# Moving the normalised-input transpose and the attention score chain one sub-step earlier, with a re-cut prologue schedule

A Trainium2 kernel in raw Bass, reviewed for correctness before it was run.

## The reference

~~~python
import numpy as np
import jax
import jax.numpy as jnp
def _softmax(x, axis=-1):
    return jax.nn.softmax(x, axis=axis)
def _gelu(x):
    return jax.nn.gelu(x, approximate=True)
def _silu(x):
    return jax.nn.silu(x)
def _sigmoid(x):
    return jax.nn.sigmoid(x)
def _layernorm(x, axis=-1, eps=1e-05):
    m = jnp.mean(x, axis=axis, keepdims=True)
    v = jnp.var(x, axis=axis, keepdims=True)
    return (x - m) / jnp.sqrt(v + eps)
def _scatter_add(tgt, idx, src, axis=0):
    return tgt.at[idx].add(src)
def _segment_sum(src, seg, n):
    return jax.ops.segment_sum(src, seg, n)
kernel_name = 'mk_xattn_ffn_d1_seqx_r8_015368'
def setup_inputs(seed: int=0):
    np.random.seed(seed)
    _w = jnp.asarray
    def _rec_inputs():
        import jax
        import jax.numpy as jnp
        _rk = jax.random.key(seed)
        x = 7.22e-05 + 1 * jax.random.normal(jax.random.fold_in(_rk, 1), (16, 256, 128), jnp.float32)
        _lenS = 256 - jax.random.randint(jax.random.fold_in(_rk, 7), (16,), 0, max(1, 256 // 4) + 1, jnp.int32)
        _lenS2 = 64 - jax.random.randint(jax.random.fold_in(_rk, 8), (16,), 0, max(1, 64 // 4) + 1, jnp.int32)
        _ctx_768P = jax.random.normal(jax.random.fold_in(_rk, 11), (16, 16, 96), jnp.float32)
        _ctx_768c = jax.random.dirichlet(jax.random.fold_in(_rk, 511), 0.3 * jnp.ones((16,), jnp.float32), (16, 64))
        _ctx_768t = jnp.einsum('bsk,bkd->bsd', _ctx_768c, _ctx_768P)
        _ctx_768t = _ctx_768t * jax.lax.rsqrt(jnp.mean(jnp.square(_ctx_768t)) + 1e-12) * 0.953939
        ctx_768 = 2.09791e-05 + 1.00001 * (_ctx_768t + 0.3 * jax.random.normal(jax.random.fold_in(_rk, 611), (16, 64, 96), jnp.float32))
        return (x, ctx_768)
    x, ctx_768 = _rec_inputs()
    def _L0_xattn_setup():
        import jax, jax.numpy as jnp
        import numpy as np
        HEADS = 8
        DIM_HEAD = 64
        SCALE = DIM_HEAD ** (-0.5)
        key = jax.random.key(seed)
        ks = jax.random.split(key, 7)
        b, n, m = (4, 256, 128)
        qd, cd, inner = (128, 96, HEADS * DIM_HEAD)
        s = lambda fan_in: 1.0 / np.sqrt(fan_in)
        return {'x': jax.random.normal(ks[0], (b, n, qd), jnp.float32), 'context': jax.random.normal(ks[1], (b, m, cd), jnp.float32), 'Wq': jax.random.normal(ks[2], (qd, inner), jnp.float32) * s(qd), 'Wk': jax.random.normal(ks[3], (cd, inner), jnp.float32) * s(cd), 'Wv': jax.random.normal(ks[4], (cd, inner), jnp.float32) * s(cd), 'Wout': jax.random.normal(ks[5], (inner, qd), jnp.float32) * s(inner), 'bout': jax.random.normal(ks[6], (qd,), jnp.float32) * 0.01}
    _L0_xattn_all = _L0_xattn_setup()
    _L0_xattn_in = {k: v for k, v in _L0_xattn_all.items() if k in ('Wq', 'Wk', 'Wv', 'Wout', 'bout')}
    del _L0_xattn_all
    def _L0_ffn_setup():
        import jax, jax.numpy as jnp
        import numpy as np
        B, S, D = (2, 256, 128)
        M = 256
        E = 8
        TOP_K = 2
        key = jax.random.key(seed)
        ks = jax.random.split(key, 5)
        std = 0.02
        return {'residual': jax.random.normal(ks[0], (B, S, D), jnp.float32), 'W_router': jax.random.normal(ks[1], (D, E), jnp.float32) * std, 'W_gate': jax.random.normal(ks[2], (E, D, M), jnp.float32) * std, 'b_gate': jnp.zeros((E, M), jnp.float32), 'W_up': jax.random.normal(ks[3], (E, D, M), jnp.float32) * std, 'b_up': jnp.zeros((E, M), jnp.float32), 'W_out': jax.random.normal(ks[4], (E, M, D), jnp.float32) * std, 'b_out': jnp.zeros((E, D), jnp.float32)}
    _L0_ffn_all = _L0_ffn_setup()
    _L0_ffn_in = {k: v for k, v in _L0_ffn_all.items() if k in ('W_router', 'W_gate', 'b_gate', 'W_up', 'b_up', 'W_out', 'b_out')}
    del _L0_ffn_all
    return {'x': x, 'ctx_768': ctx_768, 'L0_xattn_Wq': _L0_xattn_in['Wq'], 'L0_xattn_Wk': _L0_xattn_in['Wk'], 'L0_xattn_Wv': _L0_xattn_in['Wv'], 'L0_xattn_Wout': _L0_xattn_in['Wout'], 'L0_xattn_bout': _L0_xattn_in['bout'], 'L0_ffn_W_router': _L0_ffn_in['W_router'], 'L0_ffn_W_gate': _L0_ffn_in['W_gate'], 'L0_ffn_b_gate': _L0_ffn_in['b_gate'], 'L0_ffn_W_up': _L0_ffn_in['W_up'], 'L0_ffn_b_up': _L0_ffn_in['b_up'], 'L0_ffn_W_out': _L0_ffn_in['W_out'], 'L0_ffn_b_out': _L0_ffn_in['b_out']}
def reference(x, ctx_768, L0_xattn_Wq, L0_xattn_Wk, L0_xattn_Wv, L0_xattn_Wout, L0_xattn_bout, L0_ffn_W_router, L0_ffn_W_gate, L0_ffn_b_gate, L0_ffn_W_up, L0_ffn_b_up, L0_ffn_W_out, L0_ffn_b_out):
    import jax
    import jax.numpy as jnp
    def _L0_xattn_ref(x, context, Wq, Wk, Wv, Wout, bout):
        import jax, jax.numpy as jnp
        import numpy as np
        HEADS = 8
        DIM_HEAD = 64
        SCALE = DIM_HEAD ** (-0.5)
        b, n, _ = x.shape
        m = context.shape[1]
        q = (x @ Wq).reshape(b, n, HEADS, DIM_HEAD)
        k = (context @ Wk).reshape(b, m, HEADS, DIM_HEAD)
        v = (context @ Wv).reshape(b, m, HEADS, DIM_HEAD)
        sim = jnp.einsum('bihd,bjhd->bhij', q, k) * SCALE
        attn = jax.nn.softmax(sim, axis=-1)
        out = jnp.einsum('bhij,bjhd->bihd', attn, v).reshape(b, n, HEADS * DIM_HEAD)
        return out @ Wout + bout
    def _L0_ffn_ref(residual, W_router, W_gate, b_gate, W_up, b_up, W_out, b_out):
        import jax, jax.numpy as jnp
        import numpy as np
        B, S, D = (2, 256, 128)
        M = 256
        E = 8
        TOP_K = 2
        router_logits = jnp.einsum('bsd,de->bse', residual, W_router)
        router_probs = jax.nn.softmax(router_logits, axis=-1)
        top_k_probs, top_k_idx = jax.lax.top_k(router_probs, TOP_K)
        top_k_probs = top_k_probs / (jnp.sum(top_k_probs, -1, keepdims=True) + 1e-08)
        one_hot = jax.nn.one_hot(top_k_idx, E, dtype=residual.dtype)
        expert_weights = jnp.einsum('bsk,bske->bse', top_k_probs, one_hot)
        gate = jax.nn.silu(jnp.einsum('bsd,edm->ebsm', residual, W_gate) + b_gate[:, None, None, :])
        up = jnp.einsum('bsd,edm->ebsm', residual, W_up) + b_up[:, None, None, :]
        hidden = gate * up
        expert_out = jnp.einsum('ebsm,emd->ebsd', hidden, W_out) + b_out[:, None, None, :]
        output = jnp.einsum('bse,ebsd->bsd', expert_weights, expert_out)
        return output
    x = x + _L0_xattn_ref(_layernorm(x, axis=-1), ctx_768, L0_xattn_Wq, L0_xattn_Wk, L0_xattn_Wv, L0_xattn_Wout, L0_xattn_bout)
    x = x + _L0_ffn_ref(_layernorm(x, axis=-1), L0_ffn_W_router, L0_ffn_W_gate, L0_ffn_b_gate, L0_ffn_W_up, L0_ffn_b_up, L0_ffn_W_out, L0_ffn_b_out)
    return x
_drawn_inputs = setup_inputs
def setup_inputs(seed=0):
    import zlib
    import numpy as np
    out = dict(_drawn_inputs(seed))
    spreads = {'L0_ffn_b_gate': (0.0, 0.8), 'L0_ffn_b_up': (0.0, 0.8), 'L0_ffn_b_out': (0.0, 0.56)}
    factors = {'L0_xattn_bout': 4.985, 'L0_ffn_W_gate': 8.0, 'L0_ffn_W_up': 8.0, 'L0_ffn_W_out': 8.0}
    for name, (base, spread) in spreads.items():
        noise = np.random.default_rng([zlib.crc32(name.encode()), seed]).standard_normal(out[name].shape)
        drawn = base * np.exp(spread * noise) if base else spread * noise
        out[name] = jnp.asarray(drawn.astype(out[name].dtype))
    for name, factor in factors.items():
        out[name] = (out[name] * factor).astype(out[name].dtype)
    return out
~~~

## The kernel before

This version passed the check below.

Parts that the change does not touch are left out, as marked.

~~~python
from contextlib import ExitStack
import concourse.bass as bass
from concourse import mybir
F32 = mybir.dt.float32
F32R = mybir.dt.float32r
U32 = mybir.dt.uint32
ALU = mybir.AluOpType
ACT = mybir.ActivationFunctionType
AX_X = mybir.AxisListType.X
P = 128
EPS = 1e-5
NORM_EPS = 1e-8
def xattn_moe_kernel(nc, x, ctx_in, Wq, Wk, Wv, Wout, bout, Wr, Wg, bg, Wu, bu, Wo, bo, out):
    NB, SEQ, D = x.shape
    _, J, CD = ctx_in.shape
    INNER = Wq.shape[1]
    DH = 64
    H = INNER // DH
    HP = H // 2
    E, _, M = Wg.shape
    MC = M // P
    TOK = 512
    KT = TOK // P
    BT = TOK // SEQ
    NT = NB * SEQ // TOK
    CH = E * MC
    HB = H // 2
    SCALE = DH ** -0.5
    LAG = 3
    WB_PARTS = ((0, 1), (1, 4), (4, 8))
    NHB = 4
    PAIR = 2 * BT * J
# ... lines 33 to 35 left out
    ctxT_dram = [nc.dram_tensor(f"ctxT_{n}_scratch", (CD, (NT + 1) * BT * J), F32, kind="Internal").ap() for n in ("hi", "lo")]
    w_dram = nc.dram_tensor("expert_weights_scratch", (E, TOK), F32, kind="Internal").ap()
    with ExitStack() as stack:
        def sb(name, shape, dt=F32):
            return stack.enter_context(nc.sbuf_tensor(name, shape, dt))
        def sem(name):
            return stack.enter_context(nc.semaphore(name))
# ... lines 43 to 127 left out
        def bank(name):
            return stack.enter_context(nc.psum_tensor(name, [P, 512], F32))
        gate_ps = [bank("gate_ps0"), bank("gate_ps1")]
        up_ps = [bank("up_ps0"), bank("up_ps1")]
        y_ps = bank("y_ps")
        T_ps = bank("T_ps")
        S_ps = bank("S_ps")
        O_ps = bank("O_ps")
        names = (
            "x_loaded wq_loaded wk_loaded wv_loaded wout_loaded ctx_loaded small_loaded ffn_w_loaded bo_loaded ident_ready prep_T wqT_read wkT_read wvT_read "
            "prep_ctx_T prep_ctx_hi prep_ctx_lo ctxc_lo_done prep_fold prep_fold_hi prep_fold_lo ctxT_saved ctxc_loaded bgu_T bgu_ready "
            "w_hi_ready w_lo_ready wr_hi_ready wr_ready bo_hi_ready bo_lo_ready bo_ready iota_ready half_ready "
            "ln1_stats ln1_pow ln1_rstd xn_ready xT_ready xT_hi xT_lo "
            "a_ready a_hi_done a_lo_done b_ready b_hi_done b_lo_done b_moved "
            "s_ready s_maxed s_sub exp_done sums_done inv_done norm_done pT_ready pT_hi_done pT_lo_done "
            "ot_ready ot_read ott_ready x1_ready ln2_stats ln2_pow ln2_rstd xn2_ready "
            "x2T_ready x2T_hi x2T_lo router_ready route_step w_steps logits_ready route_exp w_ready wT_ready wT_done "
            "w_saved wb_loaded0 wb_loaded1 wb_loaded2 "
            "gate_ready gate_done gw_done up_ready h_done h_hi_done h_lo_done down_done "
            "y_read yT_ready y_added y_stored"
        ).split()
        S = {n: sem(n) for n in names}
        def wait(eng, name, value):
            if not isinstance(value, int) or value > 0:
                eng.wait_ge(S[name], value)
        def live(t):
            return t is not None and (not isinstance(t, int) or 0 <= t < NT)
        def first(t):
            return isinstance(t, int) and t == 0
        def prologue(t):
            return isinstance(t, int) and t < 2
        def ahead(t):
            return t if isinstance(t, int) else t % NT
        def walk(eng, step):
            for half, c in PROLOGUE:
                if half == 0:
                    step(-2, c, 0)
                elif half == 1:
                    step(-1, c, 1, early_on=False)
                else:
                    step(-1, c, 1, main_on=False)
            for c in range(5):
                step(0, c, 0)
            with eng.Fori(0, NT // 2 - 1) as pair:
                T = pair * 2
                for c in range(5, CH):
                    step(T, c, 0)
                for c in range(CH):
                    step(T + 1, c, 1)
                for c in range(5):
                    step(T + 2, c, 0)
            for c in range(5, CH):
                step(NT - 2, c, 0)
            for c in range(CH):
                step(NT - 1, c, 1)
            for c in range(5):
                step(NT, c, 0)
        PROLOGUE = ((0, 8), (0, 9), (2, 3), (0, 10), (0, 11), (0, 12), (0, 13), (0, 14), (0, 15), (1, 0), (2, 4), (1, 1), (2, 7), (1, 2), (1, 3), (1, 4), (1, 5), (1, 6), (2, 8), (1, 7), (2, 9), (1, 8), (2, 10), (1, 9), (1, 10), (1, 11), (2, 11), (1, 12), (2, 12), (1, 13), (2, 13), (1, 14), (2, 14), (1, 15), (2, 15))
        def as_f32(ap):
            return ap.bitcast(F32)
        def folded(n):
            return (S_ps, O_ps, gate_ps[0], gate_ps[1])[n][0:CD, :].rearrange("p (q d) -> p q d", d=D)
        def a_bank(tile, q):
            return ((O_ps, S_ps, up_ps[0], up_ps[1]) if prologue(tile) else (O_ps, S_ps) * 2)[q]
        def xT_bank(tile):
            return up_ps[1] if prologue(tile) and not first(tile) else T_ps
        def s_bank(tile, k):
            return up_ps[0] if prologue(tile) and k % 2 else S_ps
        def b_bank(tile, q):
            return gate_ps[q] if prologue(tile) else O_ps
        def pT_bank(tile, k):
            return T_ps if k % 2 == 0 else y_ps if first(tile) else O_ps
        def ot_bank(tile, b):
            return up_ps[0] if first(tile) and b == 1 else O_ps
        block = stack.enter_context(nc.Block())
        @block.sync
        def _(sp):
            sp.dma_start(probs[:, 0, :, :].rearrange("p h j -> p (h j)"), Wq).then_inc(S["wq_loaded"], 16)
            sp.dma_start(probs[0:CD, 1, :, :].rearrange("p h j -> p (h j)"), Wk).then_inc(S["wk_loaded"], 16)
            sp.dma_start(x1[:, :, :, :].rearrange("p a k d -> p (a k d)")[:, 0:8 * CD].rearrange("p (s c) -> p s c", c=CD),
                         ctx_in.rearrange("b j c -> (b j) c").rearrange("(s p) c -> p s c", p=P)
                         ).then_inc(S["ctx_loaded"], 16)
            sp.dma_start(x_raw[:, 0, :, :], x_t[0]).then_inc(S["x_loaded"], 16)
            sp.dma_start(probs[0:CD, 2, :, :].rearrange("p h j -> p (h j)"), Wv).then_inc(S["wv_loaded"], 16)
            sp.dma_start(probs[:, 3, :, :].rearrange("p h j -> p (h j)").rearrange("p (s d) -> p s d", d=D),
                         Wout.rearrange("(s p) d -> p s d", p=P)).then_inc(S["wout_loaded"], 16)
            sp.dma_start(bgu_raw[0:CH, :], bg.rearrange("e (m p) -> (e m) p", p=P)).then_inc(S["small_loaded"], 16)
            sp.dma_start(bgu_raw[CH:2 * CH, :], bu.rearrange("e (m p) -> (e m) p", p=P)).then_inc(S["small_loaded"], 16)
            sp.dma_start(bout_col[:, :], bout.rearrange("(d a) -> d a", a=1)).then_inc(S["small_loaded"], 16)
            sp.dma_start(wr_raw[:, :], Wr).then_inc(S["small_loaded"], 16)
            for n in range(3):
                sp.dma_start(bo_raw[n * E:(n + 1) * E, :], bo).then_inc(S["bo_loaded"], 16)
            sp.wait_ge(S["x_loaded"], 16)
            sp.dma_start(x_raw[:, 1, :, :], x_t[1]).then_inc(S["x_loaded"], 16)
            sp.dma_start(wb[:, 0:4, :].rearrange("p a n -> p (a n)").rearrange("p (e m) -> p e m", e=E),
                         Wg.rearrange("e p m -> p e m")).then_inc(S["ffn_w_loaded"], 16)
            sp.dma_start(wb[:, 4:8, :].rearrange("p a n -> p (a n)").rearrange("p (e m) -> p e m", e=E),
                         Wu.rearrange("e p m -> p e m")).then_inc(S["ffn_w_loaded"], 16)
            sp.dma_start(ffn_tmp[:, 0:4, :].rearrange("p a n -> p (a n)").rearrange("p (c d) -> p c d", d=D),
                         Wo.rearrange("e (m p) d -> p (e m) d", p=P)).then_inc(S["ffn_w_loaded"], 16)
            sp.wait_ge(S["bo_lo_ready"], 1)
            sp.dma_start(as_f32(bo_hhl[0:2 * E, :]), as_f32(bo_hi[0:2 * E, :])).then_inc(S["bo_ready"], 16)
            sp.dma_start(as_f32(bo_hhl[2 * E:3 * E, :]), as_f32(bo_lo[2 * E:3 * E, :])).then_inc(S["bo_ready"], 16)
            sp.wait_ge(S["prep_ctx_lo"], 2)
            sp.dma_start(ctxT_dram[0][:, 0:NB * J], as_f32(ctxT_hi)).then_inc(S["ctxT_saved"], 16)
            sp.dma_start(ctxT_dram[1][:, 0:NB * J], as_f32(ctxT_lo)).then_inc(S["ctxT_saved"], 16)
            sp.wait_ge(S["ctxT_saved"], 32)
            def step(T, c, odd, main_on=True, early_on=True):
                y_of, main, early = T - 1, T + 1 if main_on else None, T + 2 if early_on else None
                def index(t):
                    return t if isinstance(t, int) else sp.snap(t)
                if c == 4 and live(y_of):
                    at = index(y_of)
# ... lines 241 to 279 left out
        def _(pe):
# ... lines 281 to 355 left out
                    n_lo[:, 4 * q:4 * q + 4, :].rearrange("p h d -> p (h d)")).then_inc(S["b_ready"], 1)
            def scores(early, odd_tile, k):
                b = odd_tile * BT + k // 2
                w = slice(k * P, k * P + P)
                mm3(s_bank(early, k)[:, :], xnT_hi[:, w], xnT_lo[:, w], a_hi[:, b, :, :].rearrange("p h j -> p (h j)"),
                    a_lo[:, b, :, :].rearrange("p h j -> p (h j)")).then_inc(S["s_ready"], 1)
            def probs_T(a, k):
                pe.wait_ge(S["norm_done"], a * KT + k + 1)
                for q in range(HP):
                    last = nc.tensor.transpose(pT_bank(a, k)[:, q * P:(q + 1) * P],
                                               probs[:, k, 2 * q:2 * q + 2, :].rearrange("p h j -> p (h j)"),
                                               ident[:, :])
                last.then_inc(S["pT_ready"], 1)
            def attn_out(a, b):
                w = slice(b * SEQ, (b + 1) * SEQ)
                for q in range(HP):
                    last = mm3(ot_bank(a, b)[:, w], b_hi[:, b, q, :], b_lo[:, b, q, :], pT_hi[:, q, w], pT_lo[:, q, w],
                               start=(q == 0), stop=(q == HP - 1))
                last.then_inc(S["ot_ready"], 1)
            def step(T, c, odd, main_on=True, early_on=True):
                y_of, main, early = T - 1, T + 1 if main_on else None, T + 2 if early_on else None
                if live(T):
                    n = T * CH + c
                    rhs_h, rhs_l = xn2T_hi[:, odd, :], xn2T_lo[:, odd, :]
                    if c == 0:
                        pe.wait_ge(S["x2T_lo"], T + 1)
                    if c == 0 and isinstance(T, int) and T == 0:
                        pe.wait_ge(S["w_lo_ready"], 3)
                        pe.wait_ge(S["w_hi_ready"], 3)
                    wait(pe, "gate_done", n - 1)
                    mm3(gate_ps[c % 2][:, :], wg_hi[:, c, :], wg_lo[:, c, :], rhs_h, rhs_l).then_inc(S["gate_ready"], 1)
                    wait(pe, "h_done", n - 1)
                    mm3(up_ps[c % 2][:, :], wu_hi[:, c, :], wu_lo[:, c, :], rhs_h, rhs_l).then_inc(S["up_ready"], 1)
                t, d = (T, c - LAG) if c >= LAG else (T - 1, c - LAG + CH)
                if live(t):
                    if d == 0:
                        wait(pe, "y_read", t)
                        pe.wait_ge(S["wT_done"], t * 2 + 2)
                        if isinstance(t, int) and t == 0:
                            pe.wait_ge(S["bo_ready"], 32)
                            pe.wait_ge(S["prep_ctx_lo"], 2)
                        nc.tensor.matmul(y_ps[:, :], bo_hhl[:, :], wT_r[0:3 * E, :], start=True, stop=False)
                    pe.wait_ge(S["h_lo_done"], t * CH + d + 1)
                    mm3(y_ps[:, :], wo_hi[:, d, :], wo_lo[:, d, :], h_hi[:, d % NHB, :], h_lo[:, d % NHB, :],
                        start=False, stop=(d == CH - 1)).then_inc(S["down_done"], 1)
                if live(early):
                    if c in (5, 6) and not odd:
                        if c == 5:
                            pe.wait_ge(S["ctxc_loaded"], early * 16)
                            pe.wait_ge(S["ot_read"], early * 2)
                            pe.wait_ge(S["s_sub"], early * KT)
                        else:
                            pe.wait_ge(S["a_lo_done"], early * 2 + 2)
                        for q in (2 * (c - 5), 2 * (c - 5) + 1):
                            a_piece(early, q, a_bank(early, q))
                    if c == 7:
                        if not prologue(early):
                            pe.wait_ge(S["x1_ready"], early * 2)
                        xn_T(early)
                    if 8 <= c < 8 + KT:
                        k = c - 8
                        if k == 0:
                            pe.wait_ge(S["xT_lo"], early + 1)
                            pe.wait_ge(S["a_lo_done"], early * 2 + 4 if not odd else early * 2 + 2)
                        elif not prologue(early):
                            pe.wait_ge(S["s_sub"], early * KT + k)
                        elif k > 1:
                            pe.wait_ge(S["s_sub"], early * KT + k - 1)
                        scores(early, odd, k)
                    if c in (8, 10):
                        q = (c - 8) // 2
                        if prologue(early):
                            pe.wait_ge(S["prep_fold_lo"], 4)
                            wait(pe, "b_lo_done", early * 2)
                        elif q == 0:
                            wait(pe, "ot_read", early * 2)
                        else:
                            pe.wait_ge(S["b_lo_done"], early * 2 + 1)
                        b_piece(early, odd, q)
                if live(main):
                    if c == 0:
                        wait(pe, "wT_done", main * 2)
                        probs_T(main, 1)
                        pe.wait_ge(S["pT_lo_done"], main * KT + 1)
                        probs_T(main, 2)
                    if c == 1:
                        pe.wait_ge(S["pT_lo_done"], main * KT + 2)
                        probs_T(main, 3)
                if live(main):
                    if c == 2:
                        pe.wait_ge(S["b_moved"], main * 256 + 256)
                        pe.wait_ge(S["pT_lo_done"], main * KT + (2 if first(main) else 4))
                        attn_out(main, 0)
                    if c == 4:
                        pe.wait_ge(S["pT_lo_done"], main * KT + 4)
                        if not first(main):
                            pe.wait_ge(S["ot_read"], main * 2 + 1)
                        attn_out(main, 1)
                if c == 3 and live(y_of):
                    pe.wait_ge(S["y_read"], y_of + 1)
                    if live(main):
                        pe.wait_ge(S["pT_lo_done"], main * KT + 4)
                    for k in range(KT):
                        last = nc.tensor.transpose(T_ps[:, k * P:(k + 1) * P], yT_sb[:, k * P:(k + 1) * P], ident[:, :])
                    last.then_inc(S["yT_ready"], 1)
                if live(main):
                    if c in (4, 5):
                        b = c - 4
                        pe.wait_ge(S["ot_read"], main * 2 + b + 1)
                        if b == 0 and live(y_of):
                            pe.wait_ge(S["y_added"], y_of + 1)
                        if b == 1:
                            pe.wait_ge(S["x1_ready"], main * 2 + 1)
                        for k in (2 * b, 2 * b + 1):
                            last = nc.tensor.transpose(T_ps[:, k * P:(k + 1) * P], ot_sb[:, k * P:(k + 1) * P],
                                                       ident[:, :])
# ... lines 472 to 498 left out
                if c == 15 and live(early):
                    if first(early):
                        pe.wait_ge(S["bgu_ready"], 1)
                        pe.wait_ge(S["prep_ctx_lo"], 2)
# ... lines 503 to 505 left out
        def _(act):
# ... lines 507 to 535 left out
            for q in range(4):
                a_hi_part(0, q)
            xT_hi_part(0)
            act.wait_ge(S["prep_ctx_T"], 2)
            copy(ctxT_hi[:, 512:1024], y_ps[0:CD, :]).then_inc(S["prep_ctx_hi"], 1)
            fold_hi(2)
            fold_hi(3)
            act.wait_ge(S["bgu_T"], 1)
            copy(bgu[:, :, :].rearrange("p a c -> p (a c)"), T_ps[:, 0:2 * CH]).then_inc(S["bgu_ready"], 1)
            act.wait_ge(S["small_loaded"], 64)
            copy(wr_hl[:, 0, :], wr_raw[:, :]).then_inc(S["wr_hi_ready"], 1)
            act.wait_ge(S["bo_loaded"], 48)
            copy(bo_hi[:, :], bo_raw[:, :]).then_inc(S["bo_hi_ready"], 1)
            def hidden_hi(T, c):
                t, d = (T, c - 1) if c >= 1 else (T - 1, CH - 1)
                if live(t):
                    act.wait_ge(S["h_done"], t * CH + d + 1)
                    wait(act, "down_done", t * CH + d - NHB + 1)
                    copy(h_hi[:, d % NHB, :], h_sb(d)).then_inc(S["h_hi_done"], 1)
            def step(T, c, odd, main_on=True, early_on=True):
                y_of, main, early = T - 1, T + 1 if main_on else None, T + 2 if early_on else None
                if c == 3 and live(y_of):
                    act.wait_ge(S["down_done"], y_of * CH + CH)
                    copy(yT_sb[:, :], y_ps[:, :]).then_inc(S["y_read"], 1)
                if live(T):
                    n = T * CH + c
                    act.wait_ge(S["gate_ready"], n + 1)
                    wait(act, "gw_done", n - 1)
                    nc.scalar.activation(gate_sb(c), gate_ps[c % 2][:, :], ACT.Silu, bias=bgu[:, 0, c:c + 1]
                                         ).then_inc(S["gate_done"], 1)
                if c == 12:
                    for i in range(2):
                        if live(early):
                            act.wait_ge(S["s_sub"], early * KT + 2 * i + 2)
                            nc.scalar.activation(probs[:, 2 * i:2 * i + 2, :, :], probs[:, 2 * i:2 * i + 2, :, :],
                                                 ACT.Exp).then_inc(S["exp_done"], 1)
                        if live(main) and i == 0:
                            act.wait_ge(S["logits_ready"], main + 1)
                            nc.scalar.activation(lg_e[:, :, :], lg_d[:, :, :], ACT.Exp).then_inc(S["route_exp"], 1)
                        if i == 0:
                            hidden_hi(T, c)
                elif c != 1:
                    hidden_hi(T, c)
                if first(early) and c in (9, 10, 12):
                    if c == 9:
                        act.wait_ge(S["ffn_w_loaded"], 48)
                    w, src = ((wg_hi, wb[:, 0:4, :]), (wu_hi, wb[:, 4:8, :]), (wo_hi, ffn_tmp[:, 0:4, :]))[min(c - 9, 2)]
                    copy(w[:, :, :].rearrange("p c n -> p (c n)"), src.rearrange("p a n -> p (a n)")
                         ).then_inc(S["w_hi_ready"], 1)
                if live(early):
                    if c == 4:
                        xn_apply(early, odd)
                    if c in (5, 6) and not odd:
                        a_hi_part(early, 2 * (c - 5))
                        a_hi_part(early, 2 * (c - 5) + 1)
                    if c == 7:
                        xT_hi_part(early)
                if live(main) and c == 7:
                    act.wait_ge(S["ln2_rstd"], main + 1)
                    for k in range(KT):
                        last = nc.scalar.activation(xn2[:, k, :], x1[:, 1 - odd, k, :], ACT.Identity,
                                                    bias=nmr[:, KT + k:KT + k + 1], scale=rstd[:, KT + k:KT + k + 1])
                    last.then_inc(S["xn2_ready"], 1)
                if live(early):
                    if c in (8, 10):
                        q = (c - 8) // 2
                        act.wait_ge(S["b_ready"], early * 2 + q + 1)
                        wait(act, "b_moved", early * 256)
                        copy(bs_hi[:, 4 * q:4 * q + 4, :].rearrange("p h d -> p (h d)"), b_bank(early, q)[:, :]
                             ).then_inc(S["b_hi_done"], 1)
                for a, k, on in ((early, 0, c == 15), (main, 1, c == 0), (main, 2, c == 0), (main, 3, c == 1)):
                    if on and live(a):
                        act.wait_ge(S["pT_ready"], a * KT + k + 1)
                        if first(a) and k == 0:
                            act.wait_ge(S["ctxT_saved"], 32)
                        copy(pT_hi[:, :, k * P:(k + 1) * P], pT_bank(a, k)[:, :].rearrange("p (q n) -> p q n", q=HP)
                             ).then_inc(S["pT_hi_done"], 1)
                if c == 1:
                    hidden_hi(T, c)
                if live(main):
                    if c in (2, 4):
                        b = (c - 2) // 2
                        act.wait_ge(S["ot_ready"], main * 2 + b + 1)
                        nc.scalar.activation(ot_sb[:, b * SEQ:(b + 1) * SEQ], ot_bank(main, b)[:, b * SEQ:(b + 1) * SEQ], ACT.Identity,
                                             bias=bout_col[:, 0:1]).then_inc(S["ot_read"], 1)
                    if c == 8:
                        act.wait_ge(S["x2T_ready"], main + 1)
                        copy(xn2T_hi[:, 1 - odd, :], T_ps[:, :]).then_inc(S["x2T_hi"], 1)
                    if c == 14:
                        act.wait_ge(S["wT_ready"], main + 1)
                        wait(act, "w_saved", main * 16)
                        copy(wT[:, :], O_ps[0:4 * E, :]).then_inc(S["wT_done"], 1)
                        copy(wT_r[:, :], O_ps[0:4 * E, :]).then_inc(S["wT_done"], 1)
            walk(act, step)
        @block.gpsimd
        def _(pool):
            nc.gpsimd.memset(ident[:, :], 0.0).then_inc(S["ident_ready"], 1)
            pool.wait_ge(S["ident_ready"], 1)
            nc.gpsimd.affine_select(out=ident[:, :], in_=ident[:, :], compare_op=ALU.not_equal, fill=1.0, base=0,
                                    pattern=[[-1, P]], channel_multiplier=1).then_inc(S["ident_ready"], 1)
            nc.gpsimd.memset(m_half[:, :], -0.5).then_inc(S["half_ready"], 1)
            nc.gpsimd.iota(iota_e[:, :, :], [[0, KT], [1, E]], base=0, channel_multiplier=0,
                           allow_small_or_imprecise_dtypes=True).then_inc(S["iota_ready"], 1)
            pool.wait_ge(S["small_loaded"], 64)
            pool.wait_ge(S["half_ready"], 1)
            def w_lo(n):
                hi, lo, src = ((wg_hi, wg_lo, wb[:, 0:4, :]), (wu_hi, wu_lo, wb[:, 4:8, :]),
                               (wo_hi, wo_lo, ffn_tmp[:, 0:4, :]))[n]
                pool.wait_ge(S["w_hi_ready"], n + 1)
                nc.gpsimd.tensor_tensor(lo[:, :, :].rearrange("p c n -> p (c n)"), src.rearrange("p a n -> p (a n)"),
                                        as_f32(hi[:, :, :].rearrange("p c n -> p (c n)")), ALU.subtract
# ... lines 647 to 655 left out
            def step(T, c, odd, main_on=True, early_on=True):
# ... lines 657 to 669 left out
                if live(early):
                    if first(early) and c == 9:
                        w_lo(0)
                    if c == 13:
# ... lines 674 to 678 left out
                if live(main):
                    if first(main) and c in (1, 2):
                        w_lo(c)
                    if c == 6:
# ... lines 683 to 696 left out
        def _(dve):
            V = nc.vector
# ... lines 699 to 726 left out
                w = slice(n * 512, (n + 1) * 512)
                V.tensor_tensor(ctxT_lo[:, w], (up_ps[1], y_ps)[n][0:CD, :], as_f32(ctxT_hi[:, w]), ALU.subtract
                                ).then_inc(S["prep_ctx_lo"], 1)
            def fold_lo(n):
                dve.wait_ge(S["prep_fold_hi"], n + 1)
                hi, lo = ((m_hi, m_lo), (m_hi, m_lo), (n_hi, n_lo), (n_hi, n_lo))[n]
                hi, lo = (w[:, :, :].rearrange("p (q r) d -> p r q d", r=2)[:, n % 2, :, :] for w in (hi, lo))
                V.scalar_tensor_tensor(lo, folded(n), SCALE if n < 2 else 1.0, as_f32(hi), ALU.mult, ALU.subtract
                                       ).then_inc(S["prep_fold_lo"], 1)
            def ln1_stats(early, odd):
                dve.wait_ge(S["x_loaded"], early * 16 + 16)
                wait(dve, "ln1_rstd", early)
                stats(lambda k: x_raw[:, odd, k, :], 0, range(KT), early * 4, "ln1_stats")
            dve.wait_ge(S["prep_T"], 2)
            V.tensor_copy(ot_sb[:, 0:HP * CD], gate_ps[1][:, 0:HP * CD]).then_inc(S["wkT_read"], 1)
            ln1_stats(0, 0)
            fold_lo(0)
            fold_lo(1)
            dve.wait_ge(S["prep_ctx_hi"], 1)
            V.tensor_tensor(ctxc_lo[:, :], up_ps[1][0:CD, 0:PAIR], as_f32(ctxc_hi[:, :]), ALU.subtract
                            ).then_inc(S["ctxc_lo_done"], 1)
            ctx_lo(0)
            for q in range(4):
                a_lo_part(0, q)
            xT_lo_part(0)
            ctx_lo(1)
            fold_lo(2)
            fold_lo(3)
            dve.wait_ge(S["wr_hi_ready"], 1)
            V.tensor_tensor(wr_hl[:, 1, :], wr_raw[:, :], as_f32(wr_hl[:, 0, :]), ALU.subtract).then_inc(S["wr_ready"], 1)
            dve.wait_ge(S["bo_hi_ready"], 1)
            V.tensor_tensor(bo_lo[:, :], bo_raw[:, :], as_f32(bo_hi[:, :]), ALU.subtract).then_inc(S["bo_lo_ready"], 1)
            dve.wait_ge(S["iota_ready"], 1)
            dve.wait_ge(S["bgu_ready"], 1)
            ROUTE = 8
            def step(T, c, odd, main_on=True, early_on=True):
                y_of, main, early = T - 1, T + 1 if main_on else None, T + 2 if early_on else None
                for a, k, on in ((main, 0, c == 0), (main, 1, c == 1), (main, 2, c == 1), (main, 3, c == 2)):
                    if on and live(a):
                        dve.wait_ge(S["pT_hi_done"], a * KT + k + 1)
                        split_lo(pT_lo[:, :, k * P:(k + 1) * P], pT_bank(a, k)[:, :].rearrange("p (q n) -> p q n", q=HP),
                                 pT_hi[:, :, k * P:(k + 1) * P]).then_inc(S["pT_lo_done"], 1)
                if c == 4 and live(y_of):
                    dve.wait_ge(S["yT_ready"], y_of + 1)
                    V.tensor_tensor(y_out[:, :, :].rearrange("p k d -> p (k d)"), T_ps[:, :],
                                    x1[:, 1 - odd, :, :].rearrange("p k d -> p (k d)"), ALU.add).then_inc(S["y_added"], 1)
                if live(main):
                    if c in (5, 6):
                        b = c - 5
                        dve.wait_ge(S["ott_ready"], main * 2 + b + 1)
                        dve.wait_ge(S["x_loaded"], main * 16 + 16)
                        V.tensor_tensor(x1[:, 1 - odd, 2 * b:2 * b + 2, :],
                                        T_ps[:, b * SEQ:(b + 1) * SEQ].rearrange("p (k d) -> p k d", d=D),
                                        x_raw[:, 1 - odd, 2 * b:2 * b + 2, :], ALU.add).then_inc(S["x1_ready"], 1)
                if live(early):
                    if c == 8 and not first(early):
                        xT_lo_part(early)
                    if c in (6, 7) and not odd:
                        a_lo_part(early, 2 * (c - 6))
                        a_lo_part(early, 2 * (c - 6) + 1)
                    if 9 <= c < 9 + KT:
                        k = c - 9
                        s3 = s_bank(early, k)[:, :].rearrange("p (h j) -> p h j", h=H)
                        dve.wait_ge(S["s_ready"], early * KT + k + 1)
                        V.tensor_reduce(s_max[:, k, :], s3, AX_X, ALU.max).then_inc(S["s_maxed"], 1)
                        dve.wait_ge(S["s_maxed"], early * KT + k + 1)
                        V.tensor_tensor(probs[:, k, :, :], s3, s_max[:, k, :].unsqueeze(2).to_broadcast([P, H, J]),
                                        ALU.subtract).then_inc(S["s_sub"], 1)
                if live(main) and c == 10:
                    dve.wait_ge(S["x2T_hi"], main + 1)
                    split_lo(xn2T_lo[:, 1 - odd, :], T_ps[:, :], xn2T_hi[:, 1 - odd, :]).then_inc(S["x2T_lo"], 1)
                if live(early) and c in (9, 11):
                    q = (c - 9) // 2
                    dve.wait_ge(S["b_hi_done"], early * 2 + q + 1)
                    w = slice(4 * q, 4 * q + 4)
                    split_lo(bs_lo[:, w, :].rearrange("p h d -> p (h d)"), b_bank(early, q)[:, :],
                             bs_hi[:, w, :].rearrange("p h d -> p (h d)")).then_inc(S["b_lo_done"], 1)
                if c == 12:
                    hidden(T, c)
                if live(main) and c == 12:
                    at = main * ROUTE
                    o = O_ps[:, 0:KT * 2 * E].rearrange("p (k a e) -> p k a e", k=KT, a=2)
                    dve.wait_ge(S["router_ready"], main + 1)
                    V.tensor_copy(lg_lo[:, :, :], o[:, :, 1, :]).then_inc(S["route_step"], 1)
                    dve.wait_ge(S["route_step"], at + 1)
                    V.tensor_tensor(lg[:, :, :], o[:, :, 0, :], lg_lo[:, :, :], ALU.add).then_inc(S["route_step"], 1)
                    dve.wait_ge(S["route_step"], at + 2)
                    V.tensor_copy(lg_lo[:, :, :], lg[:, :, :])
                    for k in range(KT):
                        last = V.max(top[:, k, :], lg[:, k, :])
                    last.then_inc(S["route_step"], 1)
                    dve.wait_ge(S["route_step"], at + 3)
                    V.tensor_tensor(lg_d[:, :, :], lg[:, :, :], top[:, :, 0:1].to_broadcast([P, KT, E]), ALU.subtract
                                    ).then_inc(S["logits_ready"], 1)
                if live(y_of) and c == 14:
                    dve.wait_ge(S["y_stored"], y_of * 16 + 16)
                if c != 12:
                    hidden(T, c)
                t, d = (T, c - 2) if c >= 2 else (T - 1, c - 2 + CH)
                if live(t):
                    dve.wait_ge(S["h_hi_done"], t * CH + d + 1)
                    split_lo(h_lo[:, d % NHB, :], h_sb(d), h_hi[:, d % NHB, :]).then_inc(S["h_lo_done"], 1)
                if live(early) and c == 3:
                    ln1_stats(early, odd)
                if live(main) and c == 6:
                    dve.wait_ge(S["x1_ready"], main * 2 + 2)
                    stats(lambda k: x1[:, 1 - odd, k, :], KT, range(KT), main * 4, "ln2_stats")
                if live(main) and c == 12:
                    at = main * ROUTE
                    for k in range(KT):
                        last = V.max_index(top_at[:, k, :], top[:, k, :], lg[:, k, :])
                    last.then_inc(S["route_step"], 1)
                    dve.wait_ge(S["route_step"], at + 4)
                    V.tensor_tensor(oh1[:, :, :], iota_e[:, :, :], top_at[:, :, 0:1].to_broadcast([P, KT, E]),
                                    ALU.is_equal)
                    V.tensor_tensor(oh2[:, :, :], iota_e[:, :, :], top_at[:, :, 1:2].to_broadcast([P, KT, E]),
                                    ALU.is_equal).then_inc(S["route_step"], 1)
# ... lines 844 to 886 left out
_INS = ['x', 'ctx_768', 'L0_xattn_Wq', 'L0_xattn_Wk', 'L0_xattn_Wv', 'L0_xattn_Wout', 'L0_xattn_bout',
        'L0_ffn_W_router', 'L0_ffn_W_gate', 'L0_ffn_b_gate', 'L0_ffn_W_up', 'L0_ffn_b_up', 'L0_ffn_W_out',
        'L0_ffn_b_out']
_OUTS = [((16, 256, 128), 'float32')]
def kernel(**inputs):
# ... lines 892 to 897 left out
    for name in _INS:
        a = _np.ascontiguousarray(inputs[name])
        arrays[f"in_{name}_dram"] = a
        args.append(nc.dram_tensor(f"in_{name}_dram", a.shape, _mybir.dt.from_np(a.dtype), kind="ExternalInput").ap())
    for i, (shape, dtype) in enumerate(_OUTS):
        dt = _mybir.dt.from_np(_np.dtype(dtype))
        args.append(nc.dram_tensor(f"out_{i}_dram", shape, dt, kind="ExternalOutput").ap())
# ... lines 905 to 909 left out
~~~

## The change

The change starts the early tile's attention work one sub-step sooner. The transpose of the normalised input moves from c 7 to c 6, the four score matmuls from c 8–11 to c 7–10, and the max/subtract steps on the Vector engine from c 9–12 to c 8–11. The last subtract then no longer shares sub-step 12 with the Exp and the routing work, so the softmax has more slack. `PROLOGUE` is renumbered so that the first two tiles run the shifted steps at roughly their former positions.

~~~diff
--- before.py
+++ after.py
@@ -181,9 +181,12 @@
             for c in range(CH):
                 step(NT - 1, c, 1)
             for c in range(5):
                 step(NT, c, 0)
-        PROLOGUE = ((0, 8), (0, 9), (2, 3), (0, 10), (0, 11), (0, 12), (0, 13), (0, 14), (0, 15), (1, 0), (2, 4), (1, 1), (2, 7), (1, 2), (1, 3), (1, 4), (1, 5), (1, 6), (2, 8), (1, 7), (2, 9), (1, 8), (2, 10), (1, 9), (1, 10), (1, 11), (2, 11), (1, 12), (2, 12), (1, 13), (2, 13), (1, 14), (2, 14), (1, 15), (2, 15))
+        PROLOGUE = ((0, 7), (0, 8), (2, 3), (0, 9), (0, 10), (0, 11), (0, 12), (0, 13), (0, 14), (0, 15), (1, 0),
+                    (2, 4), (1, 1), (2, 6), (1, 2), (1, 3), (1, 4), (1, 5), (1, 6), (2, 7), (1,
+                    7), (2, 8), (1, 8), (2, 9), (1, 9), (1, 10), (1, 11), (2, 10), (2, 11), (1,
+                    12), (2, 12), (1, 13), (2, 13), (1, 14), (2, 14), (1, 15), (2, 15))
         def as_f32(ap):
             return ap.bitcast(F32)
         def folded(n):
             return (S_ps, O_ps, gate_ps[0], gate_ps[1])[n][0:CD, :].rearrange("p (q d) -> p q d", d=D)
@@ -407,14 +410,14 @@
                         else:
                             pe.wait_ge(S["a_lo_done"], early * 2 + 2)
                         for q in (2 * (c - 5), 2 * (c - 5) + 1):
                             a_piece(early, q, a_bank(early, q))
-                    if c == 7:
+                    if c == 6:
                         if not prologue(early):
                             pe.wait_ge(S["x1_ready"], early * 2)
                         xn_T(early)
-                    if 8 <= c < 8 + KT:
-                        k = c - 8
+                    if 7 <= c < 7 + KT:
+                        k = c - 7
                         if k == 0:
                             pe.wait_ge(S["xT_lo"], early + 1)
                             pe.wait_ge(S["a_lo_done"], early * 2 + 4 if not odd else early * 2 + 2)
                         elif not prologue(early):
@@ -587,9 +590,9 @@
                         xn_apply(early, odd)
                     if c in (5, 6) and not odd:
                         a_hi_part(early, 2 * (c - 5))
                         a_hi_part(early, 2 * (c - 5) + 1)
-                    if c == 7:
+                    if c == 6:
                         xT_hi_part(early)
                 if live(main) and c == 7:
                     act.wait_ge(S["ln2_rstd"], main + 1)
                     for k in range(KT):
@@ -778,15 +781,15 @@
                         V.tensor_tensor(x1[:, 1 - odd, 2 * b:2 * b + 2, :],
                                         T_ps[:, b * SEQ:(b + 1) * SEQ].rearrange("p (k d) -> p k d", d=D),
                                         x_raw[:, 1 - odd, 2 * b:2 * b + 2, :], ALU.add).then_inc(S["x1_ready"], 1)
                 if live(early):
-                    if c == 8 and not first(early):
+                    if c == 7 and not first(early):
                         xT_lo_part(early)
                     if c in (6, 7) and not odd:
                         a_lo_part(early, 2 * (c - 6))
                         a_lo_part(early, 2 * (c - 6) + 1)
-                    if 9 <= c < 9 + KT:
-                        k = c - 9
+                    if 8 <= c < 8 + KT:
+                        k = c - 8
                         s3 = s_bank(early, k)[:, :].rearrange("p (h j) -> p h j", h=H)
                         dve.wait_ge(S["s_ready"], early * KT + k + 1)
                         V.tensor_reduce(s_max[:, k, :], s3, AX_X, ALU.max).then_inc(S["s_maxed"], 1)
                         dve.wait_ge(S["s_maxed"], early * KT + k + 1)
~~~

## The check

The check is the build for the chip, then a run in the instruction-level simulator with its race detector on. The run must end, and the outputs must be finite and agree with the reference within bounds. The ways it can end:

A. it passes
B. a data race: two accesses to the same memory (SBUF, PSUM or DRAM) that nothing orders, a PSUM bank conflict among them
C. a semaphore race: a wait that different increments can meet, or an increment or clear that is not ordered with a wait and can change what the wait sees
D. deadlock or hang: instructions wait on each other for ever, whether the build finds the cycle, the simulator stops, or the run times out
E. NaN or inf turns up in an output or on the way
F. wrong values: finite, but they differ from the reference by more than the check allows
G. a read of memory that was never written or still holds another tile's data, or an access out of bounds
H. the build refuses the kernel: no space, an operand or instruction that the hardware rules do not allow, or a check of the builder such as low-precision accumulation
I. the chip stops the program with an error

## The review, before the run

**Steady state, T_ps.** `xn_T(early)` at c 6 overwrites the bank that DVE's second x1 add reads. PE waits `x1_ready >= early * 2`, which equals main*2+2, and that increment opens DVE's c 6. The add itself needs `ott_ready` from PE's c 5. There is no cycle and the bank is ordered.

**Steady state, xT chain.** PE transposes at c 6 after a_piece 2 and 3. ACT splits hi at c 6 after a_hi 2 and 3. DVE splits lo at c 7, before a_lo 2 and 3. PE's score 0 at c 7 waits for `xT_lo` and `a_lo_done >= early*2+4`, and DVE reaches both without needing a later PE instruction. Safe.

**Steady state, S_ps, probs and O_ps.** Score k above 0 waits `s_sub >= early*KT + k`, score 0 waits for `xT_lo`, and producer and consumer moved together. The last probs_T read of the previous tile is at PE c 1, before any new `s_ready`. b_piece 0 at c 8 follows score 0 in PE order, which already waited for the a_lo reads. Safe.

**Prologue, tile 1 (half 2).** `odd` is 1, so the a-part branches are skipped. Score 3 at (2, 10) needs s_sub 6, which DVE's (2, 9) supplies. up_ps[0] is free after `ot_read` 2, which PE waits for at (1, 5), before (2, 8). Safe.

**Prologue, tile 0 (half 0).** This is the place that deserves the least trust. The list used to begin at (0, 8) and now begins at (0, 7), so every engine runs `step(-2, 7, 0)` with early = 0 and odd = 0.

- PE at c 7 runs score 0, as intended.
- ACT's a branch is `c in (5, 6)`, so it does nothing there.
- DVE skips `xT_lo_part` because of `not first(early)`.
- DVE still has `if c in (6, 7) and not odd: a_lo_part(early, 2 * (c - 6))` and the call after it. Neither carries a `first(early)` guard.

So DVE runs `a_lo_part(0, 2)` and `a_lo_part(0, 3)` a second time. Its preamble already ran `for q in range(4): a_lo_part(0, q)`. The body of `a_lo_part` is not shown. Its wait on the hi part is presumably already met, since ACT ran all four hi parts for tile 0.

Consequences:

1. **a_lo.** PE's score 0 waits for `xT_lo >= 1` and `a_lo_done >= 4`. Both are met by the preamble, before the repeat. Score 0 reads `a_lo[:, 0, :, :]`, all heads of batch 0, while DVE rewrites the pieces for q = 2 and 3. After the preamble's four parts none of DVE's waits before the repeat, `iota_ready` and `bgu_ready` included, follows a score. Nothing orders the read with the write.

2. **up_ps[0].** `a_bank(0, 2)` is up_ps[0], and `s_bank(0, 1)` is up_ps[0] too. PE's score 1 at (0, 8) takes neither wait branch: tile 0 is prologue and k is not above 1. PE therefore writes the bank while the repeated a_lo_part(0, 2) may read it. That is an unordered PE write and DVE read of one PSUM bank, which the Trainium skill's PSUM page describes as a collision. If score 1 lands first, a_lo becomes scores minus a_hi.

3. **a_lo_done.** It stands at 6 after tile 0 instead of 4, and stays two high. For early = 2, PE's `a_lo_done >= early * 2 + 2` at c 6 asks for 6 and passes at once. a_piece 2 can then overwrite O_ps before DVE has read a_piece 0. The score wait of 8 is met two pieces early as well.

The extra increments only raise a count, so they cause no hang. All of them come from DVE in program order, so this is not a semaphore race. The values could be wrong too, but the unordered accesses come at the very first scores, so the race detector should speak before any comparison.

**Shapes, dtypes, space.** No allocation, operand shape or instruction form changed. Everything the repeat reads has been written.

Chances: A 5%, B 86%, C 2%, D 3%, E 0.5%, F 2%, G 0.5%, H 0.5%, I 0.5%.

Forecast: B.

## The result

The version failed with a data race.

~~~text
PsumBankConflict: PSUM bank conflict (core 0): DVE READ(up_ps0) and the earlier PE WRITE(up_ps0) both use PSUM bank 2, partitions 0-31, and nothing orders them: the earlier instruction is PE instruction #71 and engine DVE is only synchronized with PE instructions through #65. Two engines may not access one 2048-byte PSUM bank within the same 32-partition quadrant at the same time, reads included and whether or not their bytes overlap (here partitions 0-127 on PE and 0-127 on DVE): the bank is one single-ported RAM per partition and the hardware does not arbitrate. On trn2 the NEFF runs to completion and NRT reports TRAINIUM_NC_ERROR_TYPE_PSUM_COLLISION (NRT_EXEC_COMPLETED_WITH_ERR, code 1004), a colliding read can return corrupted data and a colliding Activation or DVE write is mostly dropped; measured for every pairing of a PE write, an Activation read or write and a DVE read or write in one block, clean across quadrants and across banks. Order the two with a semaphore wait, or put them on different banks. (neuron-cc's scheduler fences such pairs, in a pass concourse does not run; Tile serializes the accesses to each PSUM bank.)
Prior Instruction I-365 :  PE Matmult out=[dt.float32@up_ps0_set:[[512, 128], [1, 512]]] in=[dt.float32r@a_hi_set:[[2048, 128], [1, 512]], dt.float32r@xnT_lo_set+128:[[512, 128], [1, 128]]] start_tensor_calc=False stop_tensor_calc=True tile_size=(128, 128) tile_position=(0, 0)  update:S[s_ready]++1
Current Instruction I-2993 : DVE TensorTensor wait:S[a_hi_done]>=3 out=[dt.float32r@a_lo_set+256:[[2048, 128], [64, 2], [512, 4], [1, 64]]] in=[dt.float32@up_ps0_set:[[512, 128], [1, 512]], dt.float32@a_hi_set+256:[[2048, 128], [64, 2], [512, 4], [1, 64]]] op=AluOpType.subtract  update:S[a_lo_done]++1
~~~

## The repair

A later version passed the same check. Against the failing version:

~~~diff
--- before.py
+++ after.py
@@ -778,19 +778,19 @@
                         b = c - 5
                         dve.wait_ge(S["ott_ready"], main * 2 + b + 1)
                         dve.wait_ge(S["x_loaded"], main * 16 + 16)
                         V.tensor_tensor(x1[:, 1 - odd, 2 * b:2 * b + 2, :],
                                         T_ps[:, b * SEQ:(b + 1) * SEQ].rearrange("p (k d) -> p k d", d=D),
                                         x_raw[:, 1 - odd, 2 * b:2 * b + 2, :], ALU.add).then_inc(S["x1_ready"], 1)
                 if live(early):
                     if c == 7 and not first(early):
                         xT_lo_part(early)
-                    if c in (6, 7) and not odd:
+                    if c in (6, 7) and not odd and not first(early):
                         a_lo_part(early, 2 * (c - 6))
                         a_lo_part(early, 2 * (c - 6) + 1)
                     if 8 <= c < 8 + KT:
                         k = c - 8
                         s3 = s_bank(early, k)[:, :].rearrange("p (h j) -> p h j", h=H)
                         dve.wait_ge(S["s_ready"], early * KT + k + 1)
                         V.tensor_reduce(s_max[:, k, :], s3, AX_X, ALU.max).then_inc(S["s_maxed"], 1)
                         dve.wait_ge(S["s_maxed"], early * KT + k + 1)
                         V.tensor_tensor(probs[:, k, :, :], s3, s_max[:, k, :].unsqueeze(2).to_broadcast([P, H, J]),
~~~

## Why

**The lines.** The new list opens with `PROLOGUE = ((0, 7), (0, 8), (2, 3), ...`. A half of 0 runs `step(-2, c, 0)`, so its first entry gives early = 0, odd = 0, c = 7. On DVE, c = 7 meets this unchanged branch:

`if c in (6, 7) and not odd:`

All its conditions hold, and it has no `first(early)` guard. It therefore calls `a_lo_part(0, 2)` and `a_lo_part(0, 3)`. The DVE preamble had already run all four parts with `for q in range(4): a_lo_part(0, q)`. In the version before, the list opened at (0, 8), so no trip reached c 6 or 7 with early = 0. The schedule stood in for the missing guard.

**Why the read in the message is the repeat.**
- The current instruction waits for `a_hi_done` >= 3 and writes `a_lo_set+256`. With 64 columns per head that is head 4, so q = 2 of tile 0. It reads up_ps0, which is `a_bank(0, 2)`.
- The prior instruction takes `xnT_lo_set+128` and the `a_hi` of batch 0, and raises `s_ready`. That is `scores` with k = 1. Only a prologue tile writes odd-k scores to `up_ps[0]` by `s_bank`, and batch 0 means tile 0.
- PE's score 0 waits for `a_lo_done` >= 0 * 2 + 4 = 4, and the preamble's four parts supply exactly four. The preamble's own read of up_ps0 thus comes before score 0. A read that comes after score 1 can only be the second one.

**Why nothing orders them.** PE's waits before score 0 were met by the preamble. At k = 1 PE takes neither wait branch: tile 0 is prologue, and `elif k > 1` is false. DVE waits on `s_ready` for the first time in the following trip, (0, 8), where k = c - 8 = 0. So PE may write score 1 while the repeat has yet to read. The tool says this as "engine DVE is only synchronized with PE instructions through #65", while score 1 ends at #71.

**The repair.** The only changed line is `if c in (6, 7) and not odd and not first(early):`. It drops both repeated calls for tile 0. `first` is true only for the integer 0, so every other tile keeps its parts. This is a cure: the second read of up_ps0, the second write of `a_lo`, and the two surplus increments of `a_lo_done` all go. No wait was added. The re-cut list and the moved PE, ACT and score lines stay as they were, and the later version passed, so the earlier schedule itself passes this check once that branch is guarded.

**Not settled.** The run stopped at the first conflict. Three further results of the repeat follow from the code but were not run. DVE rewrites `a_lo` while score 0 may be reading it. `a_lo_done` stays two high, so the wait for 6 at early = 2 passes at once. If the repeat reads score 1, `a_lo` holds wrong values. The bodies of `a_lo_part` and `mm3` are left out; the instruction dump agrees with the use made of them here.

## On a chip

Yes, it can do harm. The Trainium skill's PSUM page reports that a TensorE write and a VectorE read overlapping on one bank and quadrant raise a collision error, with the run ending in status 1004 and mostly wrong data in the read. By the code, even without an overlap in time, a repeat that reads after score 1 would store scores minus `a_hi` in `a_lo`; how often either happens on a chip was not run.

## The review in hindsight

The review was right on the letter and on the place. The deciding step was to take the new first list entry, `step(-2, 7, 0)`, through PE, ACT and DVE at c = 7, branches outside the change included. That turned up the line "Neither carries a `first(early)` guard", beside an `xT_lo_part` call that does carry one.

It then matched `a_bank(0, 2)` with `s_bank(0, 1)` and found that PE takes no wait branch at k = 1. This is the pair of instructions the tool named. The review listed the unordered rewrite of `a_lo` first and the bank second; the tool reported the bank. Its assumption that the hidden body's wait on the hi part was already met agrees with the printed `wait:S[a_hi_done]>=3`.

No real flaw shows. Its safe verdicts on the steady state and on tile 1 agree with the repaired version, which kept those lines and passed.

## What to carry to other kernels

When a hand-written schedule gains a new (phase, step) pair, run every engine's step body for that pair, including branches the change does not touch: a branch may have been unguarded only because the old schedule never reached it. Work done in a preamble needs a first-tile guard in the loop body, or a schedule that has been checked not to reach that branch for the first tile. A repeated instruction can bring a late read of its PSUM bank and surplus semaphore counts, and waits that the preamble has already met cannot order it.
